# A change to a kernel

A Trainium2 kernel in raw Bass. Each change is traced through the code before it is run; then its result is given, and at the end why.

## The inputs

From the reference program:

~~~python
kernel_name = 'mk_decoder_postln_d2_seqx_r8_9d69ae'
~~~

The reference program's inputs, by name, type and shape:

~~~text
x: float32 [8, 256, 128]
ctx_768: float32 [8, 1601, 96]
mask_BxS2_bk0: bool [8, 1601]
L0_attn_Wq: float32 [128, 128]
L0_attn_Wk: float32 [128, 128]
L0_attn_Wv: float32 [128, 128]
L0_attn_Wo: float32 [128, 128]
L0_xattn_Wq: float32 [128, 128]
L0_xattn_bq: float32 [128]
L0_xattn_Wk: float32 [96, 128]
L0_xattn_bk: float32 [128]
L0_xattn_Wv: float32 [96, 128]
L0_xattn_bv: float32 [128]
L0_ffn_gate_w: float32 [32, 128]
L0_ffn_gate_bias: float32 [32]
L0_ffn_w_gate: float32 [32, 64, 128]
L0_ffn_w_up: float32 [32, 64, 128]
L0_ffn_w_down: float32 [32, 128, 64]
L0_ffn_sh_gate: float32 [128, 128]
L0_ffn_sh_up: float32 [128, 128]
L0_ffn_sh_down: float32 [128, 128]
L1_attn_W_q: float32 [128, 128]
L1_attn_b_q: float32 [128]
L1_attn_W_k: float32 [128, 128]
L1_attn_b_k: float32 [128]
L1_attn_W_v: float32 [128, 128]
L1_attn_b_v: float32 [128]
L1_attn_W_o: float32 [128, 128]
L1_attn_b_o: float32 [128]
L1_attn_rel_k_table: float32 [5, 8]
L1_attn_rel_v_table: float32 [5, 8]
L1_xattn_Wq: float32 [768, 128]
L1_xattn_bq: float32 [768]
L1_xattn_Wk: float32 [768, 96]
L1_xattn_bk: float32 [768]
L1_xattn_Wv: float32 [768, 96]
L1_xattn_bv: float32 [768]
L1_xattn_Wo: float32 [128, 768]
L1_xattn_bo: float32 [128]
L1_ffn_gate_W: float32 [8, 128]
L1_ffn_expert_W: float32 [8, 128, 128]
L1_ffn_out_W: float32 [128, 128]
~~~

## The kernel

This version passes the check below. Parts that the changes do not touch are left out, as marked.

~~~python
from contextlib import ExitStack
import concourse.bass as bass
from concourse import mybir
F32 = mybir.dt.float32
F16 = mybir.dt.float16
BF16 = mybir.dt.bfloat16
I32 = mybir.dt.int32
U8 = mybir.dt.uint8
ALU = mybir.AluOpType
ACT = mybir.ActivationFunctionType
AX = mybir.AxisListType
P = 128
NB, SEQ, D = 8, 256, 128
QT = SEQ // P
CTX, DC = 1601, 96
NK = (CTX + P - 1) // P
# ... lines 17 to 19 left out
XH, XD = 12, 64
KE = DC + 3
SHIFT = DC
NE, EI = 32, 64
EC = NE * EI // P
# ... lines 25 to 28 left out
CHUNKS = [(0, 401), (401, 400), (801, 400), (1201, 400)]
NPAIR = (NK + 1) // 2
class Count:
    def __init__(self, sem, per):
        self.sem, self.per = sem, per
    def at(self, b, n):
        assert 1 <= n <= self.per, (n, self.per)
        return b.n * self.per + n
class Batch:
    def __init__(self, n, odd):
        self.n, self.odd = n, odd
    def plus(self, k):
        return Batch(self.n + k, (self.odd + k) % 2)
    def known(self, *which):
        return isinstance(self.n, int) and self.n in which
    def next_head(self, h):
        if h < XH:
            return self, h
        return (None, None) if self.known(NB - 1) else (self.plus(1), h - XH)
# ... lines 48 to 64 left out
def counted(pieces, n):
    taken = 0
    for p in pieces:
        taken += 1
        yield
# ... lines 70 to 77 stand in the diff
LANES = P // SLOT
SHIFT_UNIT = 16.0
def key_block(g):
# ... lines 81 to 87 left out
def decoder_kernel(nc, d, out, dve_steps):
    ctx = ExitStack()
    with ctx:
        def sb(name, shape, dt=F32):
            return ctx.enter_context(nc.sbuf_tensor(name, shape, dt))
        def count(name, per=1):
            return Count(ctx.enter_context(nc.semaphore(name)), per)
# ... lines 95 to 99 left out
        xq_h = sb("xq_h", [KE, XH, SEQ], F16)
# ... lines 101 to 124 left out
        before = const("before")
# ... lines 126 to 159 left out
        ident16 = sb("ident16", [P, P], F16)
# ... lines 161 to 172 left out
        a_mat = sb("a_mat", [P, 1 + XH, KE])
        a_c = sb("a_c", [KE, 1 + XH])
        g_mat = sb("g_mat", [DC + 1, 1 + XH, D + 1])
# ... lines 176 to 184 left out
                self.xt = sb("xt" + c, [P, 1 + SEQ])
# ... lines 186 to 190 left out
                self.xmax = sb("xmax" + c, [P, QT, 4])
                self.xneg = sb("xneg" + c, [P, QT], F16)
                self.xo = sb("xo" + c, [DC + 1, SEQ])
                self.xr = sb("xr" + c, [P, QT])
        front, cross = Side("_f"), Side("_x")
# ... lines 196 to 216 left out
        contexts = [Context(), Context()]
# ... lines 218 to 247 left out
        ps = ctx.enter_context(nc.psum_tensor("ps", [P, 8, 512], F32))
        def bank(i, rows=P, c0=0, n=512):
            return ps[0:rows, i, c0:c0 + n]
# ... lines 251 to 270 left out
        folded = ctx.enter_context(nc.semaphore("folded"))
# ... lines 272 to 279 left out
        xt_ready = [count(f"xt_ready{n}") for n in range(6)]
# ... lines 281 to 312 left out
        tok_lo = count("tok_lo")
        def heads_(name, per):
            return [count(f"{name}0", per), count(f"{name}1", per * XH)]
# ... lines 316 to 323 stand in the diff
        xa_s = heads_("xa_s", NPAIR)
        xa_e = heads_("xa_e", NPAIR)
        xa_l = heads_("xa_l", NPAIR)
        xa_pv = heads_("xa_pv", 1)
        xa_o = heads_("xa_o", 1)
        xa_f = heads_("xa_f", 1)
        xa_a = heads_("xa_a", 1)
# ... lines 331 to 350 left out
        def run(eng, sublayer, begin=lambda part, i=None: None):
# ... lines 352 to 366 left out
            with eng.Fori(2, NB, 2) as i:
                begin(2, i)
                for odd in range(2):
# ... lines 370 to 373 left out
                    fronts(b, stream, PIECES[4] - IN_X0, 5, 2, 3)
            begin(3)
            stream = chain(part(6, last.plus(-1)), part(4, last))
            for _ in range(PIECES[6] + IN_X0):
                next(stream)
            fronts(last.plus(1), stream, PIECES[4] - IN_X0, 5)
# ... lines 380 to 394 stand in the diff
        def _(sp):
            for t, src in first_loads:
                sp.dma_start(t, src).then_inc(loaded_first, 16)
# ... lines 398 to 402 left out
            def load_context(b):
                if not b.known(0):
                    sp.wait_ge(c_lo.sem, c_lo.at(b.plus(-1), 1))
                    sp.wait_ge(c_ext.sem, c_ext.at(b.plus(-1), 1))
                sp.dma_start(ct32[0:DC, :], d["ctxT"][at_(b)].rearrange("a c k -> (a c) k")).then_inc(ct_in.sem, 16)
                sp.dma_start(mrow_u8[DC + 2:DC + 3, :], d["mask"][at_(b), :]).then_inc(ct_in.sem, 16)
            def load_tokens(b):
                if not b.known(0):
                    sp.wait_ge(tok_lo.sem, tok_lo.at(b.plus(-1), 1))
# ... lines 412 to 441 left out
            sp.wait_ge(x_out.sem, 16 * NB + 16)
        @block.tensor
        def _(pe):
# ... lines 445 to 447 left out
            def folding(_):
# ... lines 449 to 452 left out
                for h in range(1 + XH):
# ... lines 454 to 458 left out
                    mm(bank(h % 2, KE, 256, 1), wk, bq, start=False, stop=True, skip_group_check=True).then_inc(folded, 1)
                    yield
                for h in range(XH):
# ... lines 462 to 464 left out
                    mm(ps[DC:DC + 1, 2 + h % 2, 0:D], x1b[:, 2, h:h + 1], x1wo[:, h, :], start=True, stop=True,
                       skip_group_check=True).then_inc(folded, 1)
# ... lines 467 to 482 left out
            def self_attention(b, i):
                xt = front.xt
# ... lines 485 to 487 left out
                if i == 0 and not b.known(0):
                    pe.wait_ge(sa_r[1].sem, sa_r[1].at(b.plus(-1), 1))
                pe.wait_ge(xt_ready[3 * i].sem, xt_ready[3 * i].at(b, 1))
# ... lines 491 to 501 left out
                else:
                    mm(bank(5, P, 0, 3 * D), xt[:, 1:1 + P], w1tok, start=True, stop=True).then_inc(sa_tok[i].sem, 1)
                yield
                if i == 1:
                    pe.wait_ge(sa_v[i].sem, sa_v[i].at(b, 1))
                    mm(bank(5, P, 0, 2 * D), xt[:, 0:P], w1tok[:, D:], start=True, stop=True).then_inc(sa_tok[i].sem, 1)
# ... lines 508 to 526 left out
                if i == 1:
                    pe.wait_ge(sa_sc[1].sem, sa_sc[1].at(b, 2))
                    mm(bank(7, P, 0, 3 * D), xt[:, 1 + P:1 + 2 * P], w1tok, start=True, stop=True).then_inc(sa_tok[i].sem, 1)
                    pe.wait_ge(sa_sc[1].sem, sa_sc[1].at(b, 3))
                    mm(bank(5, P, 0, 2 * D), xt[:, P:2 * P], w1tok[:, D:], start=True, stop=True).then_inc(sa_tok[i].sem, 1)
# ... lines 532 to 534 left out
                for g in range(0, 12, 2):
# ... lines 536 to 547 left out
                    for k in range(len(heads)):
                        for n in (g, g + 1):
# ... lines 550 to 552 left out
                            rows = slice(SLOT * (h % LANES), SLOT * (h % LANES + 1))
                            m = mm(tiles(bank((6, 7, 5)[n % 3]), w)[:, k, :], qs[rows, h // LANES, t * P:(t + 1) * P], ks[rows, h // LANES, 0:w],
# ... lines 555 to 563 stand in the diff
                        for t in range(QT):
                            at = (2 * half + k) * LANES
                            m = mm(bank(5 + 2 * half, P, k * SEQ + t * P, P), nms[:, t, at:at + LANES, :].rearrange("p h r -> p (h r)"),
                                   ident16[:], start=(k == 0 and t == 0), stop=True, skip_group_check=True)
# ... lines 568 to 625 left out
            def context_attention(b):
# ... lines 627 to 629 left out
                pe.wait_ge(xt_ready[1].sem, xt_ready[1].at(b, 1))
                mm(bank(6, KE, 0, SEQ), a_mat[:, 0, :], front.xt[:, 1:1 + SEQ], start=True, stop=True).then_inc(xa_q[0].sem, 1)
# ... lines 632 to 635 left out
                for q in range(8):
                    if q >= 3:
                        pe.wait_ge(xa_xd[0].sem, xa_xd[0].at(b, q - 2))
                    t, (k0, n) = q // 4, CHUNKS[q % 4]
                    mm(bank(5 + q % 3, P, 0, n), x0q_h[:, 0, t * P:(t + 1) * P], c.h[:, k0:k0 + n], start=True, stop=True).then_inc(xa_x[0].sem, 1)
# ... lines 641 to 643 left out
                pe.wait_ge(xa_nm[0].sem, xa_nm[0].at(b, 1))
# ... lines 645 to 659 left out
                pe.wait_ge(xa_mc[0].sem, xa_mc[0].at(b, 1))
# ... lines 661 to 676 left out
                pe.wait_ge(xa_o[0].sem, xa_o[0].at(b, 1))
                for t in range(QT):
                    m = mm(ps[:, 6, t * 256:t * 256 + D + 1], front.xo[:, t * P:(t + 1) * P], g_mat[:, 0, :],
                           start=(t == 0), stop=True, skip_group_check=True)
                m.then_inc(xa_f[0].sem, 1)
                yield
# ... lines 683 to 696 stand in the diff
                if p == 0:
                    pe.wait_ge(xa_mc[1].sem, xa_mc[1].at(b, h + 1))
                if n >= 2:
                    pe.wait_ge(xa_e[1].sem, xa_e[1].at(b, n - 1))
                elif not b.known(0):
                    pe.wait_ge(xa_e[1].sem, xa_e[1].at(b.plus(-1), TOTAL - 1 + n))
# ... lines 703 to 709 left out
            def values(b, h, p):
                c, n = contexts[b.odd], NPAIR * h + p
                pe.wait_ge(xa_l[1].sem, xa_l[1].at(b, n + 1))
                if p == 0 and h > 0:
                    pe.wait_ge(xa_o[1].sem, xa_o[1].at(b, h))
                elif p == 0 and not b.known(0):
                    pe.wait_ge(xa_o[1].sem, xa_o[1].at(b.plus(-1), XH))
                for j, (kt, k_) in enumerate(pair_tiles(p)):
                    o = bank(3, DC + 1, 0, SEQ)
                    mm(o, c.tok_h[0:k_, kt, :], xp_high(n, k_, j * SEQ, SEQ), start=(kt == 0), stop=False, skip_group_check=True)
                    mm(o, c.tok_l[0:k_, kt, :], xp_high(n, k_, j * SEQ, SEQ), start=False, stop=False, skip_group_check=True)
                    m = mm(o, c.tok_h[0:k_, kt, :], xp_l[0:k_, n % 3, j * SEQ:(j + 1) * SEQ], start=False, stop=(kt == NK - 1),
# ... lines 722 to 754 stand in the diff
                pe.wait_ge(xt_ready[4].sem, xt_ready[4].at(b, 1))
                for h in range(3):
                    if h:
                        pe.wait_ge(xa_ql[1].sem, xa_ql[1].at(b, h))
# ... lines 759 to 809 stand in the diff
            def experts(b):
                if not b.known(0, 1):
                    pe.wait_ge(ff_r.sem, ff_r.at(b.plus(-2), 1))
                transposes(b, 2)
                yield
                pe.wait_ge(xt_ready[2].sem, xt_ready[2].at(b, 1))
# ... lines 816 to 819 left out
                def up(c):
# ... lines 821 to 823 left out
                    mm(bank(6 + c % 2, P, SEQ, SEQ), wu[:, c, :], x, start=False, stop=True, skip_group_check=True).then_inc(me_gu.sem, 1)
# ... lines 825 to 851 left out
                pe.wait_ge(me_cc.sem, me_cc.at(b, EC // 2))
# ... lines 853 to 866 left out
            def last_ffn(b):
                transposes(b, 5)
                yield
                if b.known(NB - 2):
                    pe.wait_ge(sa_r[1].sem, sa_r[1].at(b.plus(1), 1))
                elif b.known(NB - 1):
                    pe.wait_ge(ff_r.sem, ff_r.at(b.plus(-1), 1))
                else:
                    pe.wait_ge(xa_a[0].sem, xa_a[0].at(b.plus(2), 1))
                pe.wait_ge(xt_ready[5].sem, xt_ready[5].at(b, 1))
                for t in range(QT):
                    xx = front.xt[:, 1 + t * P:1 + (t + 1) * P]
# ... lines 879 to 885 stand in the diff
                                 lambda: cross_steps(b, 0, CUT), lambda: last_ffn(b), lambda: cross_steps(b, CUT, XH), lambda: cross_start(b),
                                 lambda: folding(b), lambda: cross_end(b)][n]())
        @block.scalar
        def _(act):
            fn = nc.scalar.activation
            def stream(b, n):
                act.wait_ge(tr_ready[n].sem, tr_ready[n].at(b, 1))
                side, bk = (cross, 4) if n == 4 else (front, 5)
                nc.scalar.copy(side.xt[:, 1:1 + SEQ], bank(bk, P, 0, SEQ)).then_inc(xt_ready[n].sem, 1)
            def self_attention(b, i):
                stream(b, 3 * i)
                yield
                if i == 0:
# ... lines 899 to 904 left out
                    nc.scalar.copy(qk_h[:], qk[:, 0:2, :]).then_inc(sa_hi[0].sem, 1)
# ... lines 906 to 912 left out
                for n in range(4):
                    act.wait_ge(sa_sp[i].sem, sa_sp[i].at(b, n + 1))
                    to, bk = slots[:, n // 2, 2 * (n % 2):2 * (n % 2) + 2, :].rearrange("p g n -> p (g n)"), bank((6, 7, 5, 6)[n])
                    if n < 2:
                        nc.scalar.copy(to, bk).then_inc(sa_sc[i].sem, 1)
                    else:
                        fn(to, bk, ACT.Identity, bias=ones16[:, 0:1]).then_inc(sa_sc[i].sem, 1)
# ... lines 920 to 928 stand in the diff
                yield
                yield
# ... lines 931 to 937 left out
            def context_high(b):
                c = contexts[b.odd]
                if not b.known(0, 1):
                    act.wait_ge(xa_s[1].sem, xa_s[1].at(b.plus(-2), TOTAL))
# ... lines 942 to 944 left out
                fn(c.h[DC:KE, :], mrow_u8[DC:KE, :], ACT.Identity, bias=xcol[DC:KE, 1:2], scale=xcol[DC:KE, 0:1]).then_inc(c_ext.sem, 1)
                nc.scalar.copy(c.h[0:DC, :], ct32[0:DC, :]).then_inc(c_hi.sem, 1)
            def tokens_high(b):
                c = contexts[b.odd]
                act.wait_ge(tok_in.sem, tok_in.at(b, 32))
                if not b.known(0, 1):
                    act.wait_ge(xa_pv[1].sem, xa_pv[1].at(b.plus(-2), XH))
                nc.scalar.copy(c.tok_h[:, 0:NK - 1, :], raw_tok[:, 0:NK - 1, :])
                nc.scalar.copy(c.tok_h[0:LASTK, NK - 1, :], raw_tok[0:LASTK, NK - 1, :]).then_inc(tok_hi.sem, 1)
# ... lines 954 to 960 stand in the diff
                fn(q_high[:, h, :], bank(bk, KE, 0, SEQ), ACT.Identity, bias=a_c[:, u:u + 1]).then_inc(xa_qh[i].sem, 1)
            def exps(b, i, h, p):
                n = NPAIR * h + p
                act.wait_ge(xa_s[i].sem, xa_s[i].at(b, n + 1))
                w, k_ = (2 * SEQ, P) if p < NPAIR - 1 else (SEQ, LASTK)
                first_bank, scale = (6, 1.0) if i == 0 else (1, XD ** -0.5)
                fn(xp_slot(i, n)[0:k_, 0:w], bank(first_bank + n % 2, k_, 0, w), ACT.Exp, scale=scale).then_inc(xa_e[i].sem, 1)
            def sums(b, i, h):
                act.wait_ge(xa_pv[i].sem, xa_pv[i].at(b, h + 1))
                if h > 0:
                    act.wait_ge(xa_f[i].sem, xa_f[i].at(b, h))
                elif i == 1 and not b.known(0):
                    act.wait_ge(xa_f[1].sem, xa_f[1].at(b.plus(-1), XH))
                side, bk = (front, 5) if i == 0 else (cross, 3)
                nc.scalar.copy(side.xo[:], bank(bk, DC + 1, 0, SEQ)).then_inc(xa_o[i].sem, 1)
# ... lines 976 to 1004 left out
                yield
            def cross_steps(b, h_from, h_to):
# ... lines 1007 to 1014 stand in the diff
                        elif p == 1 and not b.known(0):
# ... lines 1016 to 1024 stand in the diff
                yield
                for _ in range(1 + NORM):
                    yield
            def experts(b):
# ... lines 1029 to 1034 left out
                for c in range(EC + 1):
# ... lines 1036 to 1038 left out
                    for k in range(EC // 2 if c == 0 else 0):
                        act.wait_ge(me_cb.sem, me_cb.at(b, k + 1))
                        nc.scalar.copy(spread(k), bank(7 - 2 * (k % 2))).then_inc(me_cc.sem, 1)
# ... lines 1042 to 1044 left out
                nc.scalar.copy(yt, bank(5, P, 0, SEQ)).then_inc(me_yt.sem, 1)
                yield
                for _ in range(NORM):
                    yield
            def last_ffn(b):
                stream(b, 5)
# ... lines 1051 to 1057 stand in the diff
                for _ in range(PIECES[8]):
                    yield
            run(act, lambda n, b: [lambda: self_attention(b, 0), lambda: context_attention(b), lambda: experts(b), lambda: self_attention(b, 1),
                                 lambda: cross_steps(b, 0, CUT), lambda: last_ffn(b), lambda: cross_steps(b, CUT, XH), lambda: cross_start(b),
                                 lambda: folding(b), lambda: cross_end(b)][n]())
        @block.gpsimd
        def _(pool):
# ... lines 1065 to 1079 left out
            def context_attention(b):
                c = contexts[b.odd]
                for piece in range(8):
                    if piece == 1:
                        pool.wait_ge(c_hi.sem, c_hi.at(b, 1))
                    if 1 <= piece < 5:
                        k0, n = CHUNKS[piece - 1]
# ... lines 1087 to 1114 left out
        def _(dve):
            v = nc.vector
            tt, ts, stt, red = v.tensor_tensor, v.tensor_scalar, v.scalar_tensor_tensor, v.tensor_reduce
            v.memset(xk_e, 0.0).then_inc(dve_self, 1)
            v.memset(x0k_e[:], 0.0).then_inc(dve_self, 1)
            v.memset(g_mat[:, :, D:D + 1], 0.0).then_inc(dve_self, 1)
# ... lines 1121 to 1145 left out
            red(ones16[:], ident[:, 0:P:SLOT], AX.X, ALU.add).then_inc(dve_self, 1)
            dve.wait_ge(dve_self, 10)
            ts(ones16[:], ones16[:], SHIFT_UNIT, None, ALU.mult).then_inc(made, 1)
            def folding(_):
# ... lines 1150 to 1167 left out
                v.tensor_copy(g_mat[:, 0, 0:D], x0v[:]).then_inc(made, 1)
                yield
                for h in range(1 + XH):
                    dve.wait_ge(folded, h + 1)
                    v.tensor_copy(a_mat[:, h, :], bank(h % 2, P, 0, KE)).then_inc(unfolded, 1)
                    xc = xcol[0:KE, 2:3] if h == 0 else xcol[0:KE, 3:4]
                    tt(a_c[:, h:h + 1], bank(h % 2, KE, 256, 1), xc, ALU.add).then_inc(unfolded, 1)
                    yield
                for h in range(XH):
                    dve.wait_ge(folded, 1 + XH + h + 1)
                    v.tensor_copy(g_mat[:, 1 + h, 0:D], bank(2 + h % 2, DC + 1, 0, D)).then_inc(unfolded, 1)
# ... lines 1179 to 1236 left out
            def self_attention(b, i):
                res, xs = front.res[0], source[3 * i]
                yield
                if i == 0:
                    dve.wait_ge(x_in.sem, x_in.at(b, 16))
# ... lines 1242 to 1247 stand in the diff
                    for t in range(QT):
                        for f in range(2):
# ... lines 1250 to 1259 stand in the diff
                        bk = 5 if t == 0 else 7
                        tt(tok[:, t, :, :].rearrange("p a n -> p (a n)"), bank(bk, P, 0, 3 * D), bias0[:].rearrange("p a n -> p (a n)"), ALU.add)
                        step(tt(v32[:], bank(bk, P, 2 * D, D), vfar[:], ALU.add))
# ... lines 1263 to 1272 left out
                    def shifted(t):
                        bk = 5
                        tt(tok1[:, t, :, :].rearrange("p a n -> p (a n)"), bank(bk, P, 0, 2 * D), bias1[:].rearrange("p a n -> p (a n)"), ALU.add).then_inc(sa_v[1].sem, 1)
# ... lines 1276 to 1290 left out
                    yield
                yield
                for g in range(12):
# ... lines 1294 to 1310 stand in the diff
                    step(tt(smax[:], smax[:], near[:, :, 0, :], ALU.max))
# ... lines 1312 to 1317 stand in the diff
                        m = stt(near[:, :, j, :], nm, SHIFT_UNIT, near[:, :, j, :], ALU.mult, ALU.add)
                    m.then_inc(sa_ne.sem, 1)
                    step(tt(res[:], xs[:], b1o.unsqueeze(1).to_broadcast([P, QT, D]), ALU.add))
# ... lines 1321 to 1327 left out
                if i == 1:
                    dve.wait_ge(sa_nx.sem, sa_nx.at(b, 1))
                    for t in range(QT):
# ... lines 1331 to 1344 stand in the diff
                    m = v.reciprocal(rden[64 * f:64 * f + 64, :], ps[64:128, 5, f * SEQ:(f + 1) * SEQ])
                    yield
                step(m)
                settle()
                for f in range(2):
                    m = tt(ot[64 * f:64 * f + 64, :], ps[0:64, 5, f * SEQ:(f + 1) * SEQ], rden[64 * f:64 * f + 64, :], ALU.mult)
                m.then_inc(sa_ot[i].sem, 1)
                for _ in range(QUOTIENTS - 1):
                    yield
                dve.wait_ge(sa_y[i].sem, sa_y[i].at(b, 1))
# ... lines 1355 to 1372 stand in the diff
                    dve.wait_ge(xa_mr[1].sem, xa_mr[1].at(b.plus(-1), XH))
                red(side.xneg[:], side.xmax[:], AX.X, ALU.max, negate=True).then_inc(xa_nm[i].sem, 1)
            def query_low(b, i, h):
                q_high, q_low, bk, u = (x0q_h, x0q_l, 6, 0) if i == 0 else (xq_h, xq_l, 4, 1 + h)
                dve.wait_ge(xa_qh[i].sem, xa_qh[i].at(b, h + 1))
                stt(q_low[:, h, :], bank(bk, KE, 0, SEQ), a_c[:, u:u + 1], q_high[:, h, :], ALU.add, ALU.subtract).then_inc(xa_ql[i].sem, 1)
            def add(b, i, h):
                side, res, b_y = (front, front.res[0], 6) if i == 0 else (cross, cross.res[b.odd], 0)
                dve.wait_ge(xa_f[i].sem, xa_f[i].at(b, h + 1))
# ... lines 1382 to 1386 left out
                m.then_inc(xa_a[i].sem, 1)
            def residual(b):
                dve.wait_ge(xs_ready[4].sem, xs_ready[4].at(b, 1))
                if not b.known(0, 1):
                    dve.wait_ge(xs_ready[5].sem, xs_ready[5].at(b.plus(-2), 1))
                step(tt(cross.res[b.odd][:], source[4][:], x1bo.unsqueeze(1).to_broadcast([P, QT, D]), ALU.add))
            def last_norm(b):
                dve.wait_ge(xa_a[1].sem, xa_a[1].at(b, XH))
                yield from normalise(b, 5, cross, cross.res[b.odd])
            def context_attention(b):
                yield
# ... lines 1398 to 1404 stand in the diff
                yield
                yield
                for _ in range(NPAIR + 1):
# ... lines 1408 to 1410 left out
                dve.wait_ge(xa_a[0].sem, xa_a[0].at(b, 1))
                yield from normalise(b, 2, front, front.res[0])
            def cross_start(b):
                residual(b)
                yield
# ... lines 1416 to 1446 stand in the diff
                            residual(b.plus(1))
                        bn, hn = b.next_head(h + 3)
                        if p == 6 and bn is not None:
                            query_low(bn, 1, hn)
# ... lines 1451 to 1456 left out
            def experts(b):
# ... lines 1458 to 1541 left out
                for c in range(EC + 1):
# ... lines 1543 to 1547 left out
                    else:
                        if c == 1:
                            dve.wait_ge(me_cc.sem, me_cc.at(b, EC // 2))
# ... lines 1551 to 1562 left out
            def last_ffn(b):
# ... lines 1564 to 1571 left out
                step(red(fs[:, 1, :], fp[:], AX.X, ALU.add))
                settle()
                step(v.reciprocal(fs[:, 1, :], fs[:, 1, :]))
# ... lines 1575 to 1580 stand in the diff
                settle()
                step(ts(fs[:, 3, :], fs[:, 2, :], -1.0, float(E2), ALU.mult, ALU.add))
                settle()
# ... lines 1584 to 1589 stand in the diff
                settle()
                for t in range(QT):
# ... lines 1592 to 1633 left out
def layouts(a):
# ... lines 1635 to 1646 left out
    bq, bk = a["L1_attn_b_q"], a["L1_attn_b_k"]
# ... lines 1648 to 1692 left out
~~~

## The check

Each version is built for the chip and then run in the instruction-level simulator with its race detector on. The run must end, and the outputs must be finite and agree with the reference within bounds. A version can fail by a data race, a semaphore race, a deadlock, NaN or inf, wrong values, a read of memory that it has not written, or a refusal by the build. The simulator fills memory that was never written with NaN and refuses most reads of bytes that still belong to an earlier tile.

## Change 1, to the kernel above

~~~diff
--- before.py
+++ after.py
@@ -70,8 +70,10 @@
     assert taken == n, (taken, n)
 def pair_tiles(p):
     return [(kt, P if kt < NK - 1 else LASTK) for kt in (2 * p, 2 * p + 1) if kt < NK]
-STREAM_CHUNKS = [[(1, 3)], [(1, 4)], [(1, 5), (1, 6)], [(1, 7)], [(2, 0)], [(2, 1)], [(2, 2)]]
-CHUNK_BANK = [0, 0, 0, 0, 4, 0, 4, 4]
+PARTS = [(0, 512), (512, 512), (1024, 512)]
+REST = (1536, 65)
+STREAM_PARTS = [[(1, 2)], [(1, 3)], [(1, 4)], [(1, 5)], [], [(2, 0)], [(2, 1)]]
+PART_BANK = [4, 0, 0, 4, 0, 4]
 STEPS = (114, 123, 328, 50, 41)
 SLOT = 32
 GROUPS = NH // 4
@@ -316,8 +318,8 @@
         xa_q = heads_("xa_q", 1)
         xa_qh = heads_("xa_qh", 1)
         xa_ql = heads_("xa_ql", 1)
-        xa_x = heads_("xa_x", 8)
-        xa_xd = heads_("xa_xd", 8)
+        xa_x = [count("xa_x0", 8), count("xa_x1", 7 * XH)]
+        xa_xd = [count("xa_xd0", 8), count("xa_xd1", 7 * XH)]
         xa_nm = heads_("xa_nm", 1)
         xa_mr = heads_("xa_mr", 1)
         xa_mc = heads_("xa_mc", 1)
@@ -380,15 +382,17 @@
             begin(4)
             alone(part(6, last), part(9, last), part(5, last))
         NORM = 6
-        SELF = [(1, 40), (1, 20), (3, 40), (2, 25), (4, 40), (1, 60), (1, 20), (6, 30), (3, 50), (0, 40)]
+        SELF = [(1, 40), (1, 20), (3, 40), (2, 25), (7, 20), (3, 15), (1, 60), (1, 20), (6, 30), (3, 50), (0, 40)]
         WEIGHT = [SELF, [(2, 60), (0, 30)], [(8, 54), (4, 47), (17, 40), (0, 47)], SELF, None, [(0, 30)]]
         CUT = 9
         IN_X0 = 13
         QUOTIENTS = 2
         TOKENS_AT = 2
+        NEAR, FFN = 2, 2
         LOADING = 4
+        SA = 23 + NEAR
         ROUTING = 5
-        PIECES = [20 + QUOTIENTS + NORM, 17 + NORM, EC + 4 + ROUTING + EC // 4 + NORM, 20 + QUOTIENTS + NORM, CUT * NPAIR, 2 + NORM,
+        PIECES = [SA + QUOTIENTS + NORM, 17 + NORM, EC + 4 + ROUTING + EC // 4 + NORM, SA + QUOTIENTS + NORM, CUT * NPAIR, 2 + FFN + NORM,
                   (XH - CUT) * NPAIR, 10, LOADING + 2 * XH + 4, 2 + NORM]
         TOTAL = XH * NPAIR
         @block.sync
@@ -555,9 +559,10 @@
                                    start=False, stop=True, skip_group_check=True)
                             if k == len(heads) - 1:
                                 m.then_inc(sa_x[i].sem, 1)
-                    if g % 4 == 2:
-                        yield
-                yield
+                    yield
+                yield
+                for _ in range(NEAR):
+                    yield
                 pe.wait_ge(sa_nm[i].sem, sa_nm[i].at(b, 1))
                 for half in range(2):
                     for k in range(2):
@@ -683,14 +688,20 @@
                 for _ in range(NORM):
                     yield
             def project(b, h):
-                mm(bank(4, KE, 0, SEQ), a_mat[:, 1 + h, :], cross.xt[:, 1:1 + SEQ], start=True, stop=True).then_inc(xa_q[1].sem, 1)
-            def chunk(b, h, q):
-                t, (k0, n) = q // 4, CHUNKS[q % 4]
-                mm(bank(CHUNK_BANK[q], P, 0, n), xq_h[:, h, t * P:(t + 1) * P], contexts[b.odd].h[:, k0:k0 + n], start=True, stop=True).then_inc(xa_x[1].sem, 1)
-            def max_row(b, h):
+                mm(bank(4, KE, 0, SEQ), a_mat[:, 1 + h, :], cross.xt[:, 1:1 + SEQ], start=True, stop=True, skip_group_check=True).then_inc(xa_q[1].sem, 1)
+            def part_max(b, h, q):
+                t, (k0, n) = q // 3, PARTS[q % 3]
+                mm(bank(PART_BANK[q], P, 0, n), xq_h[:, h, t * P:(t + 1) * P], contexts[b.odd].h[:, k0:k0 + n], start=True, stop=True).then_inc(xa_x[1].sem, 1)
+            def rest_max(b, h, opens):
+                k0, n = REST
+                for t in range(QT):
+                    m = mm(ps[:, 0, t * 256 + D + 1:t * 256 + D + 1 + n], xq_h[:, h, t * P:(t + 1) * P], contexts[b.odd].h[:, k0:k0 + n],
+                           start=opens and t == 0, stop=True, skip_group_check=True)
+                m.then_inc(xa_x[1].sem, 1)
+            def max_row(b, h, opens=True):
                 pe.wait_ge(xa_nm[1].sem, xa_nm[1].at(b, h + 1))
                 for t in range(QT):
-                    m = mm(bank(4, 1, t * P, P), cross.xneg[:, t:t + 1], ident16[:], start=(t == 0), stop=True, skip_group_check=True)
+                    m = mm(bank(4, 1, SEQ + t * P, P), cross.xneg[:, t:t + 1], ident16[:], start=opens and t == 0, stop=True, skip_group_check=True)
                 m.then_inc(xa_mr[1].sem, 1)
             def scores(b, h, p):
                 c, n = contexts[b.odd], NPAIR * h + p
@@ -722,33 +733,42 @@
                            skip_group_check=True)
                 if p == NPAIR - 1:
                     m.then_inc(xa_pv[1].sem, 1)
-            def output(b, h):
-                pe.wait_ge(xa_o[1].sem, xa_o[1].at(b, h + 1))
-                bn, hn = b.next_head(h + 2)
-                if bn is None:
+            def output_and_rest(b, h, bn, hn):
+                if bn is not None:
+                    pe.wait_ge(xa_xd[1].sem, xa_xd[1].at(bn, 7 * hn + 5))
+                else:
                     pe.wait_ge(xa_a[1].sem, xa_a[1].at(b, h))
-                else:
-                    pe.wait_ge(xa_xd[1].sem, xa_xd[1].at(bn, 8 * hn + 6))
-                for t in range(QT):
-                    m = mm(ps[:, 0, t * 256:t * 256 + D + 1], cross.xo[:, t * P:(t + 1) * P], g_mat[:, 1 + h, :],
-                           start=(t == 0), stop=True, skip_group_check=True)
-                m.then_inc(xa_f[1].sem, 1)
-            def stream_chunk(b, h, q):
-                if q == 0 and h >= 3:
-                    pe.wait_ge(xa_a[1].sem, xa_a[1].at(b, h - 2))
+                if h is not None:
+                    pe.wait_ge(xa_o[1].sem, xa_o[1].at(b, h + 1))
+                    for t in range(QT):
+                        m = mm(ps[:, 0, t * 256:t * 256 + D + 1], cross.xo[:, t * P:(t + 1) * P], g_mat[:, 1 + h, :],
+                               start=(t == 0), stop=True, skip_group_check=True)
+                    m.then_inc(xa_f[1].sem, 1)
+                if bn is not None:
+                    rest_max(bn, hn, h is None)
+            def stream_part(b, h, q):
+                if q == 0 and h > 0:
+                    pe.wait_ge(xa_xd[1].sem, xa_xd[1].at(b, 7 * (h - 1) + 6))
                 elif q == 0 and not b.known(0):
-                    pe.wait_ge(xa_a[1].sem, xa_a[1].at(b.plus(-1), XH + h - 2))
-                elif q == 0 and h > 0:
-                    pe.wait_ge(xa_xd[1].sem, xa_xd[1].at(b, 8 * (h - 1) + 6))
-                elif q == 4:
+                    pe.wait_ge(xa_xd[1].sem, xa_xd[1].at(b.plus(-1), 7 * (XH - 1) + 6))
+                elif q == 1:
+                    if h >= 3:
+                        pe.wait_ge(xa_a[1].sem, xa_a[1].at(b, h - 2))
+                    elif not b.known(0):
+                        pe.wait_ge(xa_a[1].sem, xa_a[1].at(b.plus(-1), XH + h - 2))
+                    if h > 0:
+                        pe.wait_ge(xa_xd[1].sem, xa_xd[1].at(b, 7 * h))
+                    elif not b.known(0):
+                        pe.wait_ge(xa_xd[1].sem, xa_xd[1].at(b.plus(-1), 7 * XH))
+                elif q == 3:
                     bn, hn = b.next_head(h + 1)
                     if bn is None:
                         pe.wait_ge(xa_mc[1].sem, xa_mc[1].at(b, h))
                     else:
                         pe.wait_ge(xa_ql[1].sem, xa_ql[1].at(bn, hn + 1))
                 elif q:
-                    pe.wait_ge(xa_xd[1].sem, xa_xd[1].at(b, 8 * h + (q - 1 if q in (5, 6) else q)))
-                chunk(b, h, q)
+                    pe.wait_ge(xa_xd[1].sem, xa_xd[1].at(b, 7 * h + (2, 3, 4)[(2, 4, 5).index(q)]))
+                part_max(b, h, q)
             def cross_start(b):
                 transposes(b, 4)
                 yield
@@ -759,51 +779,58 @@
                     project(b, h)
                     yield
                 pe.wait_ge(xa_ql[1].sem, xa_ql[1].at(b, 3))
-                for q in range(8):
-                    stream_chunk(b, 0, q)
+                for q in range(6):
+                    if q == 3:
+                        pe.wait_ge(xa_xd[1].sem, xa_xd[1].at(b, 1))
+                    stream_part(b, 0, q)
                     if q % 2:
                         yield
+                output_and_rest(b, None, b, 0)
+                yield
                 max_row(b, 0)
                 yield
-                for q in range(3):
-                    stream_chunk(b, 1, q)
+                pe.wait_ge(xa_mc[1].sem, xa_mc[1].at(b, 1))
+                for q in range(2):
+                    stream_part(b, 1, q)
                 yield
             def cross_steps(b, h_from, h_to):
                 for h in range(h_from, h_to):
                     for p in range(NPAIR):
                         n = NPAIR * h + p
-                        for ahead, q in STREAM_CHUNKS[p]:
+                        joins = h == CUT and not b.known(NB - 1)
+                        for ahead, q in STREAM_PARTS[p]:
                             bn, hn = b.next_head(h + ahead)
                             if bn is not None:
-                                stream_chunk(bn, hn, q)
+                                if joins and p == 5:
+                                    pe.wait_ge(xt_ready[4].sem, xt_ready[4].at(b.plus(1), 1))
+                                stream_part(bn, hn, q)
                         bn, hn = b.next_head(h + 1)
-                        if p == 5 and bn is not None:
-                            if h == CUT and not b.known(NB - 1):
-                                pe.wait_ge(xt_ready[4].sem, xt_ready[4].at(b.plus(1), 1))
-                            max_row(bn, hn)
+                        if p == 6 and bn is not None:
+                            b2, h2_ = b.next_head(h + 2)
+                            if b2 is not None:
+                                pe.wait_ge(xa_xd[1].sem, xa_xd[1].at(b2, 7 * h2_ + 1))
+                            b3, h3 = b.next_head(h + 3)
+                            if b3 is not None:
+                                project(b3, h3)
+                            max_row(bn, hn, b3 is None)
                         scores(b, h, p)
-                        if h == CUT and p == 4 and not b.known(NB - 1):
-                            pe.wait_ge(xa_nm[1].sem, xa_nm[1].at(b, h + 2))
+                        if joins and p == 4:
+                            pe.wait_ge(xa_xd[1].sem, xa_xd[1].at(b, 7 * (h + 1) + 6))
                             transposes(b.plus(1), 4)
-                        bn, hn = b.next_head(h + 3)
-                        if p == 6 and bn is not None:
-                            bm, hm = b.next_head(h + 1)
-                            pe.wait_ge(xa_mc[1].sem, xa_mc[1].at(bm, hm + 1))
-                            project(bn, hn)
                         if n >= 2:
                             values(b, *divmod(n - 2, NPAIR))
                         elif not b.known(0):
                             values(b.plus(-1), *divmod(TOTAL + n - 2, NPAIR))
-                        if p == 3 and h > 0:
-                            output(b, h - 1)
-                        elif p == 3 and not b.known(0):
-                            output(b.plus(-1), XH - 1)
+                        if p == 4:
+                            prev = (b, h - 1) if h > 0 else (b.plus(-1), XH - 1) if not b.known(0) else (b, None)
+                            if prev[1] is not None or bn is not None:
+                                output_and_rest(*prev, bn, hn)
                         yield
             def cross_end(b):
                 values(b, XH - 1, NPAIR - 2)
                 values(b, XH - 1, NPAIR - 1)
                 yield
-                output(b, XH - 1)
+                output_and_rest(b, XH - 1, None, None)
                 yield
                 for _ in range(NORM):
                     yield
@@ -879,7 +906,8 @@
                     mm(bank(6, P, t * E2, E2), xx, f_gate, start=(t == 0), stop=True, skip_group_check=True)
                     m = mm(bank(7, P, t * 2 * D, 2 * D), xx, f_m[:], start=(t == 0), stop=True, skip_group_check=True)
                 m.then_inc(ff_l.sem, 1)
-                yield
+                for _ in range(1 + FFN):
+                    yield
                 for _ in range(NORM):
                     yield
             run(pe, lambda n, b: [lambda: self_attention(b, 0), lambda: context_attention(b), lambda: experts(b), lambda: self_attention(b, 1),
@@ -920,9 +948,11 @@
                 yield
                 yield
                 yield
-                for _ in range(3):
-                    yield
-                yield
+                for _ in range(6):
+                    yield
+                yield
+                for _ in range(NEAR):
+                    yield
                 if i == 1:
                     act.wait_ge(sa_ne.sem, sa_ne.at(b, 1))
                     fn(near[:], near[:], ACT.Exp, scale=SA_SCALE).then_inc(sa_nx.sem, 1)
@@ -954,7 +984,7 @@
             def row(b, i, h):
                 act.wait_ge(xa_mr[i].sem, xa_mr[i].at(b, h + 1))
                 q_high = x0q_h if i == 0 else xq_h
-                nc.scalar.copy(q_high[SHIFT:SHIFT + 1, h, :], bank(4 + (i == 0), 1, 0, SEQ)).then_inc(xa_mc[i].sem, 1)
+                nc.scalar.copy(q_high[SHIFT:SHIFT + 1, h, :], bank(5, 1, 0, SEQ) if i == 0 else bank(4, 1, SEQ, SEQ)).then_inc(xa_mc[i].sem, 1)
             def query(b, i, h):
                 act.wait_ge(xa_q[i].sem, xa_q[i].at(b, h + 1))
                 q_high, bk, u = (x0q_h, 6, 0) if i == 0 else (xq_h, 4, 1 + h)
@@ -1007,8 +1037,11 @@
                 for h in range(h_from, h_to):
                     for p in range(NPAIR):
                         bn, hn = b.next_head(h + 1)
-                        if p == 5 and bn is not None:
+                        if p == 6 and bn is not None:
                             row(bn, 1, hn)
+                            b3, h3 = b.next_head(h + 3)
+                            if b3 is not None:
+                                query(b3, 1, h3)
                         exps(b, 1, h, p)
                         if p == 1 and h > 0:
                             sums(b, 1, h - 1)
@@ -1016,9 +1049,6 @@
                             sums(b.plus(-1), 1, XH - 1)
                         if h == CUT and p == 4 and not b.known(NB - 1):
                             stream(b.plus(1), 4)
-                        bn, hn = b.next_head(h + 3)
-                        if p == 6 and bn is not None:
-                            query(bn, 1, hn)
                         yield
             def cross_end(b):
                 sums(b, 1, XH - 1)
@@ -1051,7 +1081,8 @@
                 yield
                 act.wait_ge(ff_d.sem, ff_d.at(b, 1))
                 fn(fp[:], fp[:], ACT.Exp).then_inc(ff_e.sem, 1)
-                yield
+                for _ in range(1 + FFN):
+                    yield
                 for _ in range(NORM):
                     yield
             def folding(_):
@@ -1242,6 +1273,7 @@
                     for j in range(2):
                         dve.wait_ge(sa_proj[0].sem, sa_proj[0].at(b, j + 1))
                         tt(qtmp[:, j, :], bank(6 + j), rope.rearrange("p a n -> p (a n)"), ALU.mult).then_inc(sa_rope.sem, 1)
+                    yield
                     dve.wait_ge(sa_rope.sem, sa_rope.at(b, 2))
                     tt(qk[:, 0:2, :], qtmp[:, 0:2, 0:SEQ], qtmp[:, 0:2, SEQ:], ALU.add).then_inc(sa_qk.sem, 1)
                     dve.wait_ge(sa_v[0].sem, sa_v[0].at(b, 1))
@@ -1250,10 +1282,11 @@
                             m = tt(value_slots(v_l, t, f, 0), bank(5, P, t * P + f * HALF * HD, HALF * HD).rearrange("p (h c) -> p h c", c=HD),
                                    value_slots(v_h, t, f, 0), ALU.subtract)
                     m.then_inc(sa_vl.sem, 1)
+                    yield
                     dve.wait_ge(sa_qk.sem, sa_qk.at(b, 1))
                     dve.wait_ge(sa_hi[0].sem, sa_hi[0].at(b, 1))
                     tt(qk_l[:], qk[:, 0:2, :], qk_h[:], ALU.subtract).then_inc(sa_lo[0].sem, 1)
-                    for _ in range(5):
+                    for _ in range(3):
                         yield
                 else:
                     def token(t):
@@ -1294,17 +1327,19 @@
                     dve.wait_ge(sa_x[i].sem, sa_x[i].at(b, g + 1))
                     t, heads = row_block(g)
                     red(smax[:, t, heads[0]:heads[-1] + 1:LANES], tiles(bank((6, 7, 5)[g % 3]), (t + 1) * P), AX.X, ALU.max).then_inc(sa_xd[i].sem, 1)
-                    if g % 4 == 3:
+                    if g % 2:
                         yield
                 dve.wait_ge(sa_xd[i].sem, sa_xd[i].at(b, 12))
                 if i == 0:
                     ts(nm, smax[:], -1.0 / SHIFT_UNIT, None, ALU.mult).then_inc(sa_nm[0].sem, 1)
-                    yield
+                    for _ in range(1 + NEAR):
+                        yield
                 else:
                     dve.wait_ge(sa_v[1].sem, sa_v[1].at(b, 4))
                     tt(prod[:, :, 0, :], tok[:, :, 0, :], tok[:, :, 1, :], ALU.mult)
                     step(tt(prod[:, :, 1, :], tok[:, :, 0, :], tok1[:, :, 0, :], ALU.mult))
                     settle()
+                    yield
                     step(red(near[:], prod[:].rearrange("p t a (h c) -> p (t a h) c", c=HD), AX.X, ALU.add))
                     settle()
                     step(tt(near[:, :, 1, :], near[:, :, 1, :], first, ALU.add))
@@ -1312,6 +1347,7 @@
                     settle()
                     step(tt(smax[:], smax[:], near[:, :, 1, :], ALU.max))
                     settle()
+                    yield
                     ts(nm, smax[:], -1.0 / SHIFT_UNIT, None, ALU.mult).then_inc(sa_nm[1].sem, 1)
                     dve.wait_ge(sa_nm[1].sem, sa_nm[1].at(b, 1))
                     for j in range(2):
@@ -1331,14 +1367,16 @@
                         tt(prod[:, t, 0, :].rearrange("p (h c) -> p h c", c=HD), tok[:, t, 2, :].rearrange("p (h c) -> p h c", c=HD), over(near[:, t, 0, :], HD), ALU.mult)
                         m = tt(prod[:, t, 1, :].rearrange("p (h c) -> p h c", c=HD), tok1[:, t, 1, :].rearrange("p (h c) -> p h c", c=HD), over(near[:, t, 1, :], HD), ALU.mult)
                     step(m)
+                    yield
                     step(tt(esum[:], near[:, :, 0, :], near[:, :, 1, :], ALU.add))
                     settle()
                     for t in range(QT):
+                        yield
                         tt(wnear[:, t, :, 0, :], prod[:, t, 0, :].rearrange("p (f n) -> p f n", f=2), prod[:, t, 1, :].rearrange("p (f n) -> p f n", f=2), ALU.add)
                         for f in range(2):
                             m = v.tensor_copy(wnear[:, t, f, 1, :].rearrange("p (h c) -> p h c", c=HD), over(esum[:, t, f * HALF:(f + 1) * HALF], HD))
                     m.then_inc(sa_w.sem, 1)
-                for _ in range(6):
+                for _ in range(6 if i == 0 else 3):
                     yield
                 dve.wait_ge(sa_u[i].sem, sa_u[i].at(b, 1))
                 for f in range(2):
@@ -1355,18 +1393,24 @@
                 tt(res[:], tiles(bank(6, P, 0, SEQ)), xs[:] if i == 0 else res[:], ALU.add).then_inc(sa_r[i].sem, 1)
                 dve.wait_ge(sa_r[i].sem, sa_r[i].at(b, 1))
                 yield from normalise(b, 3 * i + 1, front, res)
-            def reduce_chunk(b, i, h, q):
-                side, bk = (front, 5 + q % 3) if i == 0 else (cross, CHUNK_BANK[q])
-                t, c = q // 4, q % 4
-                dve.wait_ge(xa_x[i].sem, xa_x[i].at(b, 8 * h + q + 1))
-                if i == 1 and q == 0 and h > 0:
+            def reduce_chunk(b, q):
+                dve.wait_ge(xa_x[0].sem, xa_x[0].at(b, q + 1))
+                red(front.xmax[:, q // 4, q % 4:q % 4 + 1], bank(5 + q % 3, P, 0, CHUNKS[q % 4][1]), AX.X, ALU.max).then_inc(xa_xd[0].sem, 1)
+            def reduce_part(b, h, q):
+                t, c = q // 3, q % 3
+                dve.wait_ge(xa_x[1].sem, xa_x[1].at(b, 7 * h + q + 1))
+                if q == 0 and h > 0:
                     dve.wait_ge(xa_nm[1].sem, xa_nm[1].at(b, h))
-                elif i == 1 and q == 0 and not b.known(0):
+                elif q == 0 and not b.known(0):
                     dve.wait_ge(xa_nm[1].sem, xa_nm[1].at(b.plus(-1), XH))
-                red(side.xmax[:, t, c:c + 1], bank(bk, P, 0, CHUNKS[c][1]), AX.X, ALU.max).then_inc(xa_xd[i].sem, 1)
+                red(cross.xmax[:, t, c:c + 1], bank(PART_BANK[q], P, 0, PARTS[c][1]), AX.X, ALU.max).then_inc(xa_xd[1].sem, 1)
+            def reduce_rest(b, h):
+                dve.wait_ge(xa_x[1].sem, xa_x[1].at(b, 7 * h + 7))
+                rest = ps[:, 0, :].rearrange("p (t n) -> p t n", n=256)[:, :, D + 1:D + 1 + REST[1]]
+                red(cross.xmax[:, :, 3], rest, AX.X, ALU.max).then_inc(xa_xd[1].sem, 1)
             def highest(b, i, h):
                 side = (front, cross)[i]
-                dve.wait_ge(xa_xd[i].sem, xa_xd[i].at(b, 8 * h + 8))
+                dve.wait_ge(xa_xd[i].sem, xa_xd[i].at(b, 8 if i == 0 else 7 * h + 7))
                 if i == 1 and h > 0:
                     dve.wait_ge(xa_mr[1].sem, xa_mr[1].at(b, h))
                 elif i == 1 and not b.known(0):
@@ -1398,7 +1442,7 @@
                 query_low(b, 0, 0)
                 yield
                 for q in range(8):
-                    reduce_chunk(b, 0, 0, q)
+                    reduce_chunk(b, q)
                     if q % 2:
                         yield
                 highest(b, 0, 0)
@@ -1416,31 +1460,34 @@
                 for h in range(3):
                     query_low(b, 1, h)
                     yield
-                for q in range(8):
-                    reduce_chunk(b, 1, 0, q)
-                    if q == 7:
-                        highest(b, 1, 0)
+                for q in range(6):
+                    reduce_part(b, 0, q)
                     if q % 2:
                         yield
-                yield
-                for q in range(3):
-                    reduce_chunk(b, 1, 1, q)
+                reduce_rest(b, 0)
+                highest(b, 1, 0)
+                yield
+                yield
+                for q in range(2):
+                    reduce_part(b, 1, q)
                 yield
             def cross_steps(b, h_from, h_to):
                 norm = None
                 for h in range(h_from, h_to):
                     for p in range(NPAIR):
-                        for ahead, q in STREAM_CHUNKS[p]:
+                        for ahead, q in STREAM_PARTS[p]:
                             bn, hn = b.next_head(h + ahead)
                             if bn is not None:
-                                reduce_chunk(bn, 1, hn, q)
-                                if q == 7:
-                                    highest(bn, 1, hn)
-                        if norm is not None and NPAIR * h + p < 4 + NORM:
+                                reduce_part(bn, hn, q)
+                        bn, hn = b.next_head(h + 1)
+                        if p == 4 and bn is not None:
+                            reduce_rest(bn, hn)
+                            highest(bn, 1, hn)
+                        if norm is not None and NPAIR * h + p < 5 + NORM:
                             next(norm)
-                        if p == 3 and h > 0:
+                        if p == 4 and h > 0:
                             add(b, 1, h - 1)
-                        elif p == 3 and not b.known(0):
+                        elif p == 4 and not b.known(0):
                             add(b.plus(-1), 1, XH - 1)
                             norm = last_norm(b.plus(-1))
                         if h == CUT and p == 4 and not b.known(NB - 1):
@@ -1575,6 +1622,7 @@
                 settle()
                 step(tt(fp[:], fp[:], over(fs[:, 1, :], E2), ALU.mult))
                 settle()
+                yield
                 step(ts(fq[:], fp[:], 0.3, None, ALU.is_gt))
                 settle()
                 step(red(fs[:, 2, :], fq[:], AX.X, ALU.add))
@@ -1584,6 +1632,7 @@
                 tt(fs[:, 3, :], fs[:, 3, :], fp[:, :, 0], ALU.mult)
                 step(tt(fs[:, 2, :], fs[:, 2, :], fp[:, :, 1], ALU.mult))
                 settle()
+                yield
                 for t in range(QT):
                     m = stt(res[:, t, :], bank(7, P, t * 2 * D, D), fs[:, 3, t:t + 1], xs[:, t, :], ALU.mult, ALU.add)
                 step(m)
~~~

### Trace

1. Hunks in order.
- Constants: `PARTS` (3×512), `REST` (1536, 65), `STREAM_PARTS`, `PART_BANK = [4,0,0,4,0,4]`.
- `xa_x[1]`, `xa_xd[1]`: 7 per head.
- `SELF`, `NEAR`, `FFN`, `SA`, `PIECES`.
- PE self-attention: extra yields.
- PE `part_max`, `rest_max` (bank 0), `max_row` (bank 4, columns 256+).
- `output_and_rest`, `stream_part`: new waits.
- PE `cross_start`, `cross_steps`, `cross_end`: project and row at p=6, output at p=4.
- PE/ACT `last_ffn`, ACT self-attention: yields.
- ACT `row` reads bank 4 at 256; `row`, `query` before `exps` at p=6.
- DVE self-attention: yields.
- DVE `reduce_part`, `reduce_rest`, `highest`, `cross_start`, `cross_steps`, norm bound 5+NORM.
- DVE `last_ffn`: two yields.

2. Piece counts. SA = 25 against the old 20, so +5. PE: g yields go from 3 (g=2,6,10) to 6, plus NEAR = +5. ACT: 3→6, plus 2 = +5. DVE i=0: two new yields and 5→3 cancel; g gives +3; `1 + NEAR` gives +2; total +5. DVE i=1: +3, +2 single yields, then +1 +2 against 6→3; total +5. `SELF`: (4) became (7),(3), which is +6. `WEIGHT[5] = [(0, 30)]` covers a part of many pieces with count 0, so counts are not an exact sum of pieces; the reader of `WEIGHT` is left out. `last_ffn`: +2 on all three engines. `cross_start` PE: 1+3+3+1+1+1 = 10 as `PIECES[7]`; DVE: 1+3+3+1+1+1 = 10. ACT `cross_start` is left out. GpSimd's self-attention pieces are left out.

3. Geometry. 1536+65 = 1601. Rest columns are 129..193 and 385..449; output columns 0..128 and 256..384: disjoint. Each part is 512 fp32, one bank. `xmax` columns 0..2 come from parts, 3 from `reduce_rest`, all before `highest` waits 7h+7. Increment order: q0..q5, then rest, matching 7h+q+1 and 7h+7 on both engines.

4. Written bits. `rest_max` with `opens` false follows output's `start=(t == 0)`; the Trainium skill, PSUM page, states that a first matmul clears bits over the whole bank on its quadrants, so rest overwrites. `max_row` without start follows `project` (KE=99, four quadrants cleared), so partition 0, columns 256..511 overwrite. With h None or b3 None the start is set.

5. Steady schedule, head h. PE: p0 q2(h+1) bank 0; p1 q3 bank 4; p2 q4 bank 0; p3 q5 bank 4; p4 output(h−1)+rest(h+1) bank 0; p5 q0(h+2) bank 4; p6 q1(h+2) bank 0, project(h+3), max_row(h+1) bank 4.

6. Bank 0. q2 waits 7h+2 (q1 reduced); q4 waits 7h+3 (q2); output waits 7hn+5 (q4). q1(H) waits `xa_a` H−2, the add of head H−3 = h−1, and 7H, the rest of head H−1. Covered. Is `reduce_rest` reading while PE writes output? It waits the rest increment, which comes later; the Trainium skill, TensorE page, states matmuls complete in program order. The tail output waits `xa_a.at(b, h)`: for head 10 at h=11 of the last batch, add(9) ran at h=10 p4, after `reduce_rest(11)`; PE waits value 10, add(9)'s increment, issued after that read on the FIFO vector queue. This mirrors an in-order retirement assumption; it is the weakest link so far.

7. Bank 4, cross_steps. q3(H) waits `xa_ql` at (H+1)+1, i.e. query_low of head H+1. At h p1, H = h+1, so it waits query_low(h+2), issued at head h−1 p6 (h−1+3). Correct. ACT `row(h)` precedes `query(h+2)` on ACT, and query_low waits `xa_qh`, so the row read is ordered. q5 waits 7H+4 (q3). q0(H) waits 7(H−1)+6 (q5 of H−1). project waits 7(h+2)+1 (q0).

8. Question: at p6, does ACT or DVE read bank 4 while PE writes it? PE issues `project` (inc `xa_q`), then `max_row`, which waits `xa_nm`. ACT does `row` first, waiting `xa_mr`, then `query`. So query's read follows max_row's completion. DVE query_low waits `xa_qh`, after both ACT reads. No two engines share bank 4 at once.

9. Tail without b2: last batch h=10, p6: next_head(12) is None, no wait on q0; `max_row(11, True)` waits `xa_nm` 12, set by `highest(11)` after xd 7·11+7, covering q5(11). At h=9: b2 = head 11, b3 None; fine. q3(11) at h=10 p1 waits `xa_mc` 11, row(10), done at h=9 p6. q3(10) at h=9 p1 waits query_low(11) from h=8 p6, after row(9). Covered.

10. Join, h=CUT=9. p4: `transposes(b+1, 4)` into bank 4 waits 7·10+6 (q5 of head 10). ACT `stream` reads bank 4, incs `xt_ready[4]`; p5 q0(11) waits it. project(b+1, 0) at p6 reads `cross.xt`, ordered likewise. Overwrite of `cross.xt` by `stream`: last reader project(11) at h=8 p6, before the transposes on PE. Closed. Removed wait `xa_nm(h+2)` is replaced by this one.

11. Query buffer reuse. `row(h+1)` writes `xq_h[96, h+1]`; readers part/rest of h+1 finished through xd→nm→mr. scores(h+1, 0) waits `xa_mc` h+2. `query(b+1, 0)` at h=9 writes slot 0, long after scores(0). The removed `xa_mc` wait before project guarded columns 0..255 shared with the row; now they are disjoint. Does project(h+3) collide with earlier row(h) or query(h+2) reads? q3's wait closed those.

12. `cross_start`. q0 follows `xa_ql` 3. q1, q2 (wait 2), q3 waits xd 1 and `xa_ql` 2, q4 waits 3, q5 waits 4; rest waits 5, opens. max_row(0) waits `xa_nm` 1, covering q5. Then `xa_mc` 1, q0(1) waits 6, q1(1): batch 0 skips add, waits 7. In cross_steps h=0, q3(1) waits `xa_ql` 3, already met; is q0(1)'s reduce ordered? q2(1) waited 7+2 = 9 ≥ 8. Closed. That also holds in steady state.

13. h=0 p4, batch 0: prev (b, None), rest opens. q1(2) at p6 waits 14. Fine. Later batches: q1(2) waits `xa_a(b−1, 12)`, add at h=0 p4. Matches. q1(b+1, 0) at h=10 p6 waits at(b, 10) = add(9), at p4.

14. Cycles. DVE p4: reduce_rest waits PE rest, which waits `xa_o` from ACT p1. `highest(h+1)` waits `xa_mr` h+1, max_row(h) at the previous p6. ACT p6 `row` waits PE p6 before scores. Every wait points to the same or an earlier step. `xmax` reuse: q0(h+2) waits `xa_nm` h+2, from p4. `xneg` reuse is covered by `xa_mr`.

15. Norm. Created at n=4, advanced for n=5..10: six, as before (4..9). All within part 4. Later start of the norm shifts interleaving with `last_ffn`; `run` is left out.

16. Weighing. Every new PSUM access has a wait chain, counts agree per engine, and no cycle appears. Open items: the `SELF` sum of +6 against +5, unseen interleaving, and the tail link of step 6. The riskiest new access is the shared bank 4 at p6, closed by `row` preceding `query` behind `act.wait_ge(xa_mr...)`. The forecast is a pass.

Verdict before the run: it passes the check (chance of passing: 62 in 100).

### Result

The version passed the check. It also gave the right result on a Trainium2 chip.

## Why change 1 passed

A near version failed with a data race:

~~~text
PsumBankConflict: PSUM bank conflict (core 0): DVE READ(ps) and the earlier PE WRITE(ps) both use PSUM bank 0, partitions 0-31, and nothing orders them: the earlier instruction is PE instruction #1051 and engine DVE is only synchronized with PE instructions through #1049.
Prior Instruction I-1511 :  PE Matmult out=[dt.float32@ps_set+256:[[4096, 128], [1, 129]]] in=[dt.float32@g_mat_set+129:[[1677, 97], [1, 129]], dt.float32@xo_x_set+128:[[256, 97], [1, 128]]] start_tensor_calc=False stop_tensor_calc=True tile_size=(128, 128) tile_position=(0, 0)  update:S[xa_f1]++1
[cut]
~~~

From that version to this one:

~~~diff
--- before.py
+++ after.py
@@ -693,9 +693,9 @@
                 t, (k0, n) = q // 3, PARTS[q % 3]
                 mm(bank(PART_BANK[q], P, 0, n), xq_h[:, h, t * P:(t + 1) * P], contexts[b.odd].h[:, k0:k0 + n], start=True, stop=True).then_inc(xa_x[1].sem, 1)
-            def rest_max(b, h):
+            def rest_max(b, h, opens):
                 k0, n = REST
                 for t in range(QT):
                     m = mm(ps[:, 0, t * 256 + D + 1:t * 256 + D + 1 + n], xq_h[:, h, t * P:(t + 1) * P], contexts[b.odd].h[:, k0:k0 + n],
-                           start=(t == 0), stop=True, skip_group_check=True)
+                           start=opens and t == 0, stop=True, skip_group_check=True)
                 m.then_inc(xa_x[1].sem, 1)
             def max_row(b, h, opens=True):
@@ -737,6 +737,5 @@
                 if bn is not None:
                     pe.wait_ge(xa_xd[1].sem, xa_xd[1].at(bn, 7 * hn + 5))
-                    rest_max(bn, hn)
-                elif h is not None:
+                else:
                     pe.wait_ge(xa_a[1].sem, xa_a[1].at(b, h))
                 if h is not None:
@@ -744,6 +743,8 @@
                     for t in range(QT):
                         m = mm(ps[:, 0, t * 256:t * 256 + D + 1], cross.xo[:, t * P:(t + 1) * P], g_mat[:, 1 + h, :],
-                               start=(bn is None and t == 0), stop=True, skip_group_check=True)
+                               start=(t == 0), stop=True, skip_group_check=True)
                     m.then_inc(xa_f[1].sem, 1)
+                if bn is not None:
+                    rest_max(bn, hn, h is None)
             def stream_part(b, h, q):
                 if q == 0 and h > 0:
~~~

The tightest place is PSUM bank 0 at p=4, which now holds both the head output (columns 0..128, 256..384) and the rest scores (129..193, 385..449). `reduce_rest` waits only for `xa_x[1].at(b, 7 * h + 7)`, the increment on the last `rest_max` matmul. In the passing version `rest_max(bn, hn, h is None)` comes last in `output_and_rest`. Matmuls complete in program order, as step 6 notes, so that one increment also covers the output matmuls.

The near version issued `rest_max(bn, hn)` before the output. The increment then fired with the two output matmuls still to come. The message fits: the PE write is at `ps_set+256`, 129 columns, from `g_mat` and `xo_x`, updating `xa_f1`, which is the t=1 output matmul. It is #1051, while DVE is synchronized only through #1049, two matmuls earlier. The DVE reader is cut from the message, but the printed waits single out `reduce_rest`: it waits on the last rest matmul, while `add` waits `xa_f`, which #1051 itself raises.

The deciding rule is in the message and in the Trainium skill, PSUM page: two engines on one bank × quadrant collide even on disjoint columns. The `start` flags moved with the order, so the first matmul in the bank clears its bits. In its printed lines `add` waits `xa_f` only, but `reduce_rest` precedes it on DVE in the same step.

The trace in hindsight. Step 6 decided it: the rest increment follows the output matmuls, the order the near version lacked. Steps 16 and 6 named bank 4 and the tail as riskier than this.

The tail link of step 6 is true: "add(9) ran at h=10 p4, after `reduce_rest(11)`; PE waits value 10". Output of head 10 waits `xa_a.at(b, 10)`, which is add(9); that holds. Step 2 is unproven, not false, where it takes "`WEIGHT[5] = [(0, 30)]` covers a part of many pieces" as grounds; the reader of `WEIGHT` is left out, so this was a guess. Step 11 gives a wrong ground for dropping the `xa_mc` wait, "now they are disjoint": disjoint columns of bank 4 do not prevent a collision. The wait can go because `project` now precedes `max_row` and `row` waits `xa_mr`, as step 8 shows.

Steps 2 and 15 rested on left-out lines. The pass settles the `SELF` sum of +6 against +5, the interleaving, and the checker's view of the tail link.

To carry over. When a second matmul group is packed into a PSUM bank that another engine reads, check that what the reader's engine has waited on by then covers the last matmul written to that bank in that round; disjoint columns do not protect it.
